# A change to a kernel

A Trainium2 kernel in raw Bass. Each change is traced through the code before it is run; then its result is given, and at the end why.

## The inputs

The reference program's inputs, by name, type and shape:

~~~text
x: float32 [8, 256, 256]
ctx_1024: float32 [8, 256, 256]
fside_Bx1xSxS2_0: float32 [8, 1, 256, 256]
L0_attn_in_proj_w: float32 [256, 1288]
L0_attn_conv_weight: float32 [768, 1, 4]
L0_attn_conv_bias: float32 [768]
L0_attn_dt_bias: float32 [8]
L0_attn_A_log: float32 [8]
L0_attn_D_param: float32 [8]
L0_attn_norm_weight: float32 [512]
L0_attn_out_proj_w: float32 [512, 256]
L0_xattn_Wq: float32 [1024, 256]
L0_xattn_Wk: float32 [1024, 256]
L0_xattn_Wv: float32 [1024, 256]
L0_xattn_Wo: float32 [256, 1024]
L0_ffn_g1: float32 [256]
L0_ffn_g2: float32 [256]
L0_ffn_wq: float32 [256, 256]
L0_ffn_wk: float32 [256, 64]
L0_ffn_wv: float32 [256, 64]
L0_ffn_wo: float32 [256, 256]
L0_ffn_gate: float32 [256, 4]
L0_ffn_w1: float32 [4, 256, 768]
L0_ffn_w2: float32 [4, 768, 256]
L0_ffn_w3: float32 [4, 256, 768]
~~~

## The kernel

This version passes the check below. Parts that the changes do not touch are left out, as marked.

~~~python
from contextlib import ExitStack
import numpy as np
import concourse.bass as bass
from concourse import mybir
F32 = mybir.dt.float32
I32 = mybir.dt.int32
FR = mybir.dt.float32r
ALU = mybir.AluOpType
ACT = mybir.ActivationFunctionType
AX_X = mybir.AxisListType.X
P = 128
B, S, D = 8, 256, 256
# ... lines 13 to 124 left out
def keep_busy(pe, bank, K, n):
    for _ in range(n):
        pe.matmul(bank[:].rearrange("p (a b) -> p a b", b=P), K["identr"][:],
                  K["identr"][:].unsqueeze(1).to_broadcast([P, GN // P, P]), start=True, stop=True)
# ... lines 129 to 241 left out
def stage_mamba(nc, ctx, g, I, W, RAWS, K, XN, XG, CX, ps, s, w, last):
    with ExitStack() as own:
# ... lines 244 to 268 left out
        upto, after = K["const"][:, C_UPTO:C_UPTO + P], K["const"][:, C_AFTER:C_AFTER + P]
# ... lines 270 to 315 left out
        def _(pe):
# ... lines 317 to 338 left out
            def front(t):
                c = t % QT
                if t == 0:
                    pe.wait_ge(s["conv_done"], CT)
                    keep_busy(pe, SM, K, 3)
# ... lines 344 to 941 left out
def stage_attention(nc, ctx, g, I, W, K, XN, XG, RAW, rows_of, ps, s, weights_in, last):
    weights, at_rows, at_out = rows_of
    with ExitStack() as own:
# ... lines 945 to 978 left out
        ident, identr = K["const"][:, C_ID:C_ID + P], K["identr"][:]
# ... lines 980 to 1050 left out
        def _(pe):
            keep_busy(pe, OB[1], K, 16)
            transposes_in(pe, xr, ident, TB, KD, s["y_normed"], s["y_turned"])
            keep_busy(pe, OB[1], K, 10)
# ... lines 1055 to 1136 left out
            keep_busy(pe, OB[1], K, 8)
# ... lines 1138 to 1140 left out
            keep_busy(pe, BB, K, 6)
# ... lines 1142 to 1186 left out
            else:
                keep_busy(pe, OB[1], K, 12)
# ... lines 1189 to 1352 left out
                if NORM <= n < NORM + GT + 5:
                    next_norm(n - NORM)
                if n - AHEAD - 2 in NEXT:
                    k = NEXT.index(n - AHEAD - 2)
                    dve.wait_ge(s["next_high"], k + 1)
                    part_low(dve, ul[:, k, :], BB[:], uh[:, k, :]).then_inc(s["next_low"], 1)
                if n >= AHEAD and n - AHEAD < NHD and not by_scalar(n - AHEAD):
                    place(n - AHEAD)
                if n - AHEAD - 1 in EVENTS:
                    scale_heads(EVENTS.index(n - AHEAD - 1))
            scale_heads(3)
            def add(t):
                dve.wait_ge(s["out_projected"], t + 1)
                dve.wait_ge(s["layer_norm_ready"], t + 1)
                dve.tensor_tensor(ln[:, t, :], ln[:, t, :], RB[t][:, 0:D], ALU.add).then_inc(s["h_ready"], 1)
            def add_x(t):
                dve.wait_ge(s["h_ready"], t + 1)
                dve.tensor_tensor(XG[:, t, :], XG[:, t, :], ln[:, t, :], ALU.add).then_inc(s["residual_added"], 1)
            def norm(hf):
                dve.wait_ge(s["h_squares"], QT * (hf + 1))
                two = slice(hf * QT, (hf + 1) * QT)
                inverse_root(dve, ch, rs[:, two], ss[:, two], D * RMS_EPS, (nt[:, 0, two], nt[:, 1, two], nt[:, 2, two]))
                for t in range(hf * QT, (hf + 1) * QT):
                    dve.tensor_scalar(xr[:, t, :], ln[:, t, :], rs[:, t:t + 1], float(D) ** 0.5,
                                      ALU.mult, ALU.mult).then_inc(s["h_normed"], 1)
            def low(hf):
                dve.wait_ge(s["h_high"], (hf + 1) * KD)
                for k in range(KD):
                    part_low(dve, half(ol, hf)[:, k, :], turned(TB[1 - hf])[:, k, :], half(oh, hf)[:, k, :],
                             K["g2"][:, k:k + 1]).then_inc(s["h_low"], 1)
            add(0)
            add(1)
            norm(0)
            add(2)
            add_x(0)
            add(3)
            add_x(1)
            norm(1)
            low(0)
            add_x(2)
            add_x(3)
            low(1)
            ch.sync()
def stage_experts(nc, ctx, I, K, W, RAW, normed_rows, out, at_stage, ps, s, stored):
    with ExitStack() as own:
        def sb(name, shape, dt=F32):
            return own.enter_context(nc.sbuf_tensor("e_" + name, shape, dt))
        wl = sb("up_low", [P, NE, KD, UP], FR), sb("down_low", [P, NE, HT, D], FR)
        wh = sb("up_high", [P, NE, KD, UP], FR), sb("down_high", [P, NE, HT, D], FR)
        assert nc.sbuf_base >= at_stage + 4 * (2 * KD * GN + GT * D)
        up_w, down_w = (wh[0], wl[0]), (wh[1], wl[1])
        tables = sb("tables", [P, C_ALL - C_N])
        iota, tok, left = (tables[:, c - C_N:c - C_N + n] for c, n in ((C_IOTA, P), (C_TOK, NT), (C_LEFT, NT)))
        lg = K["logits"]
        ex, rank, tmp, sel, comb, cum, pos, off = (sb(n, [P, NT, NE]) for n in "ex rank tmp sel comb cum pos off".split())
        mx, sm = sb("mx", [P, NT]), sb("sm", [P, NT])
        gt, eq = sb("gt", [P, NT, NE, NE]), sb("eq", [P, NT, NE, NE])
        PAD = NT // 2
        run = [sb(f"run{i}", [P, PAD + NT, NE]) for i in range(2)]
        pos_i, row_i, slot_i = (sb(n, [P, NT, NE], I32) for n in ("pos_i", "row_i", "slot_i"))
        rowf, slotf = sb("rowf", [P, NT, NE]), sb("slotf", [P, NT, NE])
        tiles_i, tiles, begin = sb("tiles_i", [P, NE], I32), sb("tiles", [P, NE]), sb("begin", [P, NE + 1])
        ch_, cl_ = sb("comb_high", [P, NT, NE], FR), sb("comb_low", [P, NT, NE], FR)
        idf, ws, past = sb("idf", [P, SW]), sb("ws", [P, SW]), sb("past", [P, SW])
        ids, which = sb("ids", [P, SW], I32), sb("which", [P, SW], I32)
        whichf = sb("whichf", [P, SW])
        xg = sb("xg", [P, 3, D])
        with ExitStack() as lists:
            in_row, in_slot, marks = (lists.enter_context(nc.sbuf_tensor("e_" + n, shape, dt)) for n, shape, dt in
                                      (("in_row", [P, 2, NT, P], FR), ("in_slot", [P, NT, SW], F32),
                                       ("marks", [P, 2, NT, 3 * SW], FR)))
        xh, xl = sb("xh", [P, 2, KD, P], FR), sb("xl", [P, 2, KD, P], FR)
        th, p3 = sb("th", [P, 2, HID]), sb("p3", [P, 2, HID])
        hh, hl = sb("hh", [P, 2, HT, P], FR), sb("hl", [P, 2, HT, P], FR)
        ys = sb("ys", [P, 2, D])
        ident = K["const"][:, C_ID:C_ID + P]
        upto, after = K["const"][:, C_UPTO:C_UPTO + P], K["const"][:, C_AFTER:C_AFTER + P]
        low_of = K["const"][:, C_LOW:C_LOW + NE * NE].rearrange("p (e j) -> p e j", e=NE)
        LG, SUMS, LIST = ps[7], ps[6], ps[5]
        UA, UB, UC, HT0, HT1, XB, DN = ps[0], ps[1], ps[2], ps[3], ps[4], ps[5], ps[6:8]
        END = HID - MID
        gathered = [s[f"gathered_{i}"] for i in range(3)]
        PIECES = [x for e in range(NE) for x in ((0, e, 0), (0, e, 1), (1, e, 0))]
        BY_VECTOR = (0, 1, 2, 3, 6, 9)
        BY_POOL = [i for i in range(len(PIECES)) if i not in BY_VECTOR]
        FIRST_LOWS = 4
        def lows(e, part):
            last = 3 * e + (1, 2)[part]
            return sum(i <= last for i in BY_VECTOR), sum(i <= last for i in BY_POOL)
        def piece(ws_, i):
            part, e, k = PIECES[i]
            return ws_[1][:, e].rearrange("p a b -> p (a b)") if part else ws_[0][:, e, k]
        block = own.enter_context(nc.Block())
        @block.sync
        def _(sp):
            sp.wait_ge(stored, 32)
            sp.dma_start(tables[:], I["const"][:, C_N:C_ALL]).then_inc(s["tables_in"], 16)
            sp.wait_ge(s["tables_in"], 16)
            sp.wait_ge(s["weights_in"], 64 * NE)
            sp.wait_ge(s["scattered"], 16 * SLOTS)
        @block.gpsimd
        def _(pool):
            def low_piece(j):
                i = BY_POOL[j]
                pool.wait_ge(s["weights_high"], i + 1)
                pool.tensor_tensor(piece(wl, i), piece(RAW, i), piece(wh, i).bitcast(F32),
                                   ALU.subtract).then_inc(s["weights_low_by_pool"], 1)
            def gather(n):
                if n >= 3:
                    pool.wait_ge(s["x_turned"], n - 2)
                pool.indirect_dma_start(xg[:, n % 3, :], None, normed_rows,
                                        bass.IndirectOffsetOnAxis(ap=ids[:, n:n + 1], axis=0)).then_inc(gathered[n % 3], 16)
            pool.wait_ge(s["slots_ready"], 1)
            for n in range(3):
                gather(n)
            low_piece(0)
            low_piece(1)
            for n in range(SLOTS):
                if n + 3 < SLOTS:
                    gather(n + 3)
                for j in range(2 * n + 2, min(2 * n + 4, len(BY_POOL))):
                    low_piece(j)
                pool.wait_ge(s["rows_scaled"], n + 1)
                if n:
                    pool.wait_ge(s["scattered"], 16 * n)
                pool.indirect_dma_start(out, bass.IndirectOffsetOnAxis(ap=ids[:, n:n + 1], axis=0), ys[:, n % 2, :], None,
                                        compute_op=ALU.add).then_inc(s["scattered"], 16)
        @block.tensor
        def _(pe):
            gate_logits(pe, LG, K, W, s["logits_ready"])
            pe.wait_ge(s["chosen"], 1)
            chosen = sel[:].rearrange("p t e -> p (t e)")
            pe.matmul(SUMS[:, 0:NT * NE], upto, chosen, start=True, stop=True)
            pe.matmul(SUMS[:, NT * NE:2 * NT * NE], upto, chosen, start=True, stop=False)
            pe.matmul(SUMS[:, NT * NE:2 * NT * NE], after, chosen, start=False, stop=True).then_inc(s["counted"], 1)
            for e in range(NE):
                pe.wait_ge(s["positions_ready"], e + 1)
                for t in range(NT):
                    ins = pe.matmul(LIST[:, 0:3 * SW], in_row[:, e % 2, t], marks[:, e % 2, t], start=e == t == 0,
                                    stop=e == NE - 1 and t == NT - 1)
                ins.then_inc(s["lists_ready"], 1)
            def turn_x(n):
                pe.wait_ge(gathered[n % 3], 16 * (n // 3 + 1))
                if n:
                    pe.wait_ge(s["x_low"], KD * n)
                for k in range(KD):
                    ins = pe.transpose(XB[:, k * P:(k + 1) * P], xg[:, n % 3, k * P:(k + 1) * P], ident)
                ins.then_inc(s["x_turned"], 1)
            def weights_ready(n, part):
                by_vector, by_pool = lows(min(n, NE - 1), part)
                if by_vector:
                    pe.wait_ge(s["weights_low_by_vector"], by_vector)
                if by_pool:
                    pe.wait_ge(s["weights_low_by_pool"], by_pool)
            def up(n, e, bank, c0, ready):
                if n < NE and c0 == 0:
                    weights_ready(n, 0)
                for k in range(KD):
                    ins = split_matmul(pe, bank[:], (xh[:, n % 2, k], xl[:, n % 2, k]),
                                       [w[:, bass.ds(e, 1), k, c0:c0 + MID].rearrange("p a b -> p (a b)") for w in up_w],
                                       k == 0, k == KD - 1)
                ins.then_inc(ready, 1)
            def turn_hidden(n):
                pe.wait_ge(s["last_ready"], n + 1)
                pe.wait_ge(s["first_ready"], n + 1)
                if n:
                    pe.wait_ge(s["hidden_low"], 2 * n)
                for m in range(HT):
                    bank, c = (HT0, m * P) if m < 4 else (HT1, (m - 4) * P)
                    ins = pe.transpose(bank[:, c:c + P], p3[:, n % 2, m * P:(m + 1) * P], ident)
                    if m in (3, HT - 1):
                        ins.then_inc(s["hidden_turned"], 1)
            def down(n, e):
                if n >= 2:
                    pe.wait_ge(s["rows_scaled"], n - 1)
                if n < NE:
                    weights_ready(n, 1)
                for m in range(HT):
                    if m in (0, 4):
                        pe.wait_ge(s["hidden_low"], 2 * n + 1 + m // 4)
                    ins = split_matmul(pe, DN[n % 2][:, 0:D], (hh[:, n % 2, m], hl[:, n % 2, m]),
                                       [w[:, bass.ds(e, 1), m, :].rearrange("p a b -> p (a b)") for w in down_w],
                                       m == 0, m == HT - 1)
                ins.then_inc(s["down_ready"], 1)
            pe.wait_ge(s["slots_ready"], 1)
            turn_x(0)
            expert = [None] * 2
            for n in range(SLOTS + 1):
                if n < SLOTS:
                    e = expert[n % 2] = pe.value_load(which[0:1, n:n + 1], min_val=0, max_val=NE - 1)
                    pe.wait_ge(s["x_low"], KD * (n + 1))
                    if n:
                        pe.wait_ge(s["first_silu"], n)
                    up(n, e, UA, 0, s["up_first"])
                if n:
                    turn_hidden(n - 1)
                if n < SLOTS:
                    up(n, e, UB, MID, s["up_last"])
                if n + 1 < SLOTS:
                    turn_x(n + 1)
                if n < SLOTS:
                    up(n, e, UC, 2 * MID, s["up_mid"])
                if n:
                    down(n - 1, expert[(n - 1) % 2])
        @block.scalar
        def _(act):
            act.wait_ge(s["logits_ready"], 1)
            act.activation(lg[:, NT - GT:NT, :], LG[:, 0:GT * NE].rearrange("p (t e) -> p t e", e=NE),
                           ACT.Copy).then_inc(s["logits_copied"], 1)
            act.wait_ge(s["logits_shifted"], 1)
            act.activation(ex[:], ex[:], ACT.Exp).then_inc(s["gate_exp"], 1)
            act.wait_ge(stored, 32)
            act.wait_ge(s["weights_in"], 64 * NE)
            for i in range(len(PIECES)):
                act.activation(piece(wh, i), piece(RAW, i), ACT.Copy).then_inc(s["weights_high"], 1)
                if i == 5:
                    act.wait_ge(s["chosen"], 2)
                    act.activation(ch_[:], comb[:], ACT.Copy).then_inc(s["weights_rounded"], 1)
            def x_high(n):
                act.wait_ge(s["x_turned"], n + 1)
                for k in range(KD):
                    part_high(act, xh[:, n % 2, k], XB[:, k * P:(k + 1) * P], K["g2"][:, k:k + 1]).then_inc(s["x_high"], 1)
            x_high(0)
            for n in range(SLOTS + 1):
                if n < SLOTS:
                    act.wait_ge(s["up_first"], n + 1)
                    act.activation(th[:, n % 2, 0:MID], UA[:], ACT.Tanh, scale=0.5).then_inc(s["first_tanh"], 1)
                if n:
                    act.wait_ge(s["hidden_turned"], 2 * n - 1)
                    if n >= 3:
                        act.wait_ge(s["down_ready"], n - 2)
                    act.activation(hh[:, (n - 1) % 2, 0:4].rearrange("p a b -> p (a b)"), HT0[:], ACT.Copy).then_inc(s["hidden_high"], 1)
                    act.wait_ge(s["hidden_turned"], 2 * n)
                    act.activation(hh[:, (n - 1) % 2, 4:HT].rearrange("p a b -> p (a b)"), HT1[:, 0:END],
                                   ACT.Copy).then_inc(s["hidden_high"], 1)
                if n < SLOTS:
                    act.wait_ge(s["up_last"], n + 1)
                    act.activation(th[:, n % 2, MID:HID], UB[:, 0:END], ACT.Tanh, scale=0.5).then_inc(s["last_tanh"], 1)
                if n + 1 < SLOTS:
                    x_high(n + 1)
        @block.vector
        def _(dve):
            ch = Chain(dve, s["chain"])
            def low_piece(j):
                i = BY_VECTOR[j]
                dve.wait_ge(s["weights_high"], i + 1)
                dve.tensor_tensor(piece(wl, i), piece(RAW, i), piece(wh, i).bitcast(F32),
                                  ALU.subtract).then_inc(s["weights_low_by_vector"], 1)
            for r in run:
                ch.then(dve.memset(r[:, 0:PAD], 0.0))
            ch.then(dve.memset(begin[:, 0:1], 1.0))
            dve.wait_ge(s["logits_copied"], 1)
            ch.link(dve.tensor_reduce(mx[:], lg[:], AX_X, ALU.max))
            dve.tensor_tensor(ex[:], lg[:], mx[:].unsqueeze(2).to_broadcast([P, NT, NE]), ALU.subtract).then_inc(s["logits_shifted"], 1)
            dve.wait_ge(s["gate_exp"], 1)
            mine = ex[:].unsqueeze(3).to_broadcast([P, NT, NE, NE])
            other = ex[:].unsqueeze(2).to_broadcast([P, NT, NE, NE])
            ch.then(dve.tensor_tensor(gt[:], other, mine, ALU.is_gt))
            ch.link(dve.tensor_tensor(eq[:], other, mine, ALU.is_equal))
            ch.link(dve.tensor_tensor(eq[:], eq[:], low_of.unsqueeze(1).to_broadcast([P, NT, NE, NE]), ALU.mult))
            ch.link(dve.tensor_tensor(gt[:], gt[:], eq[:], ALU.add))
            ch.link(dve.tensor_reduce(rank[:], gt[:], AX_X, ALU.add))
            dve.tensor_scalar(sel[:], rank[:], 1.5, None, ALU.is_lt).then_inc(s["chosen"], 1)
            ch.link(dve.scalar_tensor_tensor(out=tmp[:], in0=rank[:], scalar=1.5, in1=ex[:], op0=ALU.is_lt, op1=ALU.mult))
            ch.link(dve.tensor_reduce(sm[:], tmp[:], AX_X, ALU.add))
            ch.link(dve.reciprocal(sm[:], sm[:]))
            dve.scalar_tensor_tensor(out=comb[:], in0=tmp[:], scalar=0.5, in1=sm[:].unsqueeze(2).to_broadcast([P, NT, NE]),
                                     op0=ALU.mult, op1=ALU.mult).then_inc(s["chosen"], 1)
            dve.wait_ge(s["tables_in"], 16)
            dve.wait_ge(s["chosen"], 2)
            leftb = left.unsqueeze(2).to_broadcast([P, NT, NE])
            ch.link(dve.tensor_tensor(off[:], sel[:], leftb, ALU.mult))
            ch.then(dve.scalar_tensor_tensor(out=off[:], in0=leftb, scalar=-1.0, in1=off[:], op0=ALU.add, op1=ALU.subtract))
            dve.wait_ge(s["counted"], 1)
            sums = SUMS[:, 0:2 * NT * NE].rearrange("p (c t e) -> p c t e", c=2, e=NE)
            ch.link(dve.tensor_copy(run[0][:, PAD:], sums[:, 1]))
            ch.then(dve.tensor_tensor(cum[:], sums[:, 0], run[0][:, PAD:], ALU.subtract))
            for j in range(4):
                a, b, d = run[j % 2], run[(j + 1) % 2], 1 << j
                ch.link(dve.tensor_tensor(b[:, PAD:], a[:, PAD:], a[:, PAD - d:PAD + NT - d], ALU.add))
            every = run[0][:, PAD:]
            ch.then(dve.tensor_tensor(pos[:], every, cum[:], ALU.add))
            ch.link(dve.tensor_scalar(tiles[:], every[:, NT - 1], 1.0, float(P - 1), ALU.max, ALU.add))
            ch.then(dve.tensor_copy(tiles_i[:], tiles[:]))
            ch.link(dve.tensor_tensor(pos[:], pos[:], off[:], ALU.add))
            ch.then(dve.tensor_scalar(tiles_i[:], tiles_i[:], 7, None, ALU.logical_shift_right))
            ch.link(dve.tensor_copy(pos_i[:], pos[:]))
            ch.then(dve.tensor_scalar(row_i[:], pos_i[:], P - 1, None, ALU.bitwise_and))
            ch.then(dve.tensor_scalar(slot_i[:], pos_i[:], 7, None, ALU.logical_shift_right))
            ch.link(dve.tensor_copy(tiles[:], tiles_i[:]))
            ch.then(dve.tensor_copy(rowf[:], row_i[:]))
            ch.then(dve.tensor_copy(slotf[:], slot_i[:]))
            for e in range(NE):
                ch.link(dve.tensor_tensor(begin[:, e + 1:e + 2], begin[:, e:e + 1], tiles[:, e:e + 1], ALU.add))
            ch.then(dve.tensor_tensor(tmp[:], slotf[:], tiles[:].unsqueeze(1).to_broadcast([P, NT, NE]), ALU.is_lt))
            ch.link(dve.tensor_tensor(slotf[:], slotf[:], begin[:, 0:NE].unsqueeze(1).to_broadcast([P, NT, NE]), ALU.add))
            ch.link(dve.tensor_tensor(slotf[:], slotf[:], tmp[:], ALU.mult))
            shape = [P, NT, SW]
            numbers = iota[:, 1:SW + 1]
            dve.wait_ge(s["weights_rounded"], 1)
            ch.link(dve.tensor_tensor(cl_[:], comb[:], ch_[:].bitcast(F32), ALU.subtract))
            for e in range(NE):
                if e >= 2:
                    dve.wait_ge(s["lists_ready"], e - 1)
                ch.then(dve.tensor_tensor(in_slot[:], numbers.unsqueeze(1).to_broadcast(shape),
                                          slotf[:, :, e].unsqueeze(2).to_broadcast(shape), ALU.is_equal))
                ch.link(dve.tensor_tensor(in_row[:, e % 2], iota.unsqueeze(1).to_broadcast([P, NT, P]),
                                          rowf[:, :, e].unsqueeze(2).to_broadcast([P, NT, P]), ALU.is_equal))
                for i, v in enumerate((tok, ch_[:, :, e].bitcast(F32), cl_[:, :, e].bitcast(F32))):
                    ch.then(dve.tensor_tensor(marks[:, e % 2, :, i * SW:(i + 1) * SW], in_slot[:],
                                              v.unsqueeze(2).to_broadcast(shape), ALU.mult))
                ch.sync()
                dve.sem_inc(s["positions_ready"], 1)
            ch.link(dve.tensor_scalar(whichf[:], numbers, begin[:, 1:2], None, ALU.is_ge))
            for e in range(2, NE):
                ch.link(dve.scalar_tensor_tensor(out=whichf[:], in0=numbers, scalar=begin[:, e:e + 1], in1=whichf[:],
                                                 op0=ALU.is_ge, op1=ALU.add))
            ch.then(dve.tensor_copy(which[:], whichf[:]))
            ch.then(dve.tensor_scalar(past[:], numbers, begin[:, NE:NE + 1], tok[:, 0:1], ALU.is_ge, ALU.mult))
            dve.wait_ge(s["lists_ready"], NE)
            ch.link(dve.tensor_copy(ws[:], LIST[:, SW:2 * SW]))
            ch.then(dve.tensor_tensor(ws[:], ws[:], LIST[:, 2 * SW:3 * SW], ALU.add))
            ch.link(dve.tensor_tensor(idf[:], past[:], LIST[:, 0:SW], ALU.add))
            ch.link(dve.tensor_copy(ids[:], idf[:]))
            dve.sem_inc(s["slots_ready"], 1)
            def x_low(n):
                dve.wait_ge(s["x_high"], KD * (n + 1))
                for k in range(KD):
                    part_low(dve, xl[:, n % 2, k], XB[:, k * P:(k + 1) * P], xh[:, n % 2, k],
                             K["g2"][:, k:k + 1]).then_inc(s["x_low"], 1)
            def silu(n, bank, cols, tanh, done):
                dve.wait_ge(tanh, n + 1)
                dve.scalar_tensor_tensor(out=th[:, n % 2, cols], in0=th[:, n % 2, cols], scalar=1.0, in1=bank,
                                         op0=ALU.add, op1=ALU.mult).then_inc(done, 1)
            def gated(n, bank, cols, silu_, done):
                dve.wait_ge(silu_, n + 1)
                dve.tensor_tensor(p3[:, n % 2, cols], th[:, n % 2, cols], bank, ALU.mult).then_inc(done, 1)
            def hidden_low(n):
                for i, (bank, m) in enumerate(((HT0[:], slice(0, 4)), (HT1[:, 0:END], slice(4, HT)))):
                    dve.wait_ge(s["hidden_high"], 2 * n + i + 1)
                    part_low(dve, hl[:, n % 2, m].rearrange("p a b -> p (a b)"), bank,
                             hh[:, n % 2, m].rearrange("p a b -> p (a b)")).then_inc(s["hidden_low"], 1)
            def scale_rows(n):
                dve.wait_ge(s["down_ready"], n + 1)
                if n >= 2:
                    dve.wait_ge(s["scattered"], 16 * (n - 1))
                dve.tensor_scalar(ys[:, n % 2, :], DN[n % 2][:, 0:D], ws[:, n:n + 1], None, ALU.mult).then_inc(s["rows_scaled"], 1)
            low_piece(0)
            low_piece(1)
            x_low(0)
            low_piece(2)
            low_piece(3)
            for n in range(SLOTS + 1):
                if n < SLOTS:
                    silu(n, UA[:], slice(0, MID), s["first_tanh"], s["first_silu"])
                if n:
                    hidden_low(n - 1)
                if n < SLOTS:
                    silu(n, UB[:, 0:END], slice(MID, HID), s["last_tanh"], s["last_silu"])
                    gated(n, UB[:, END:MID], slice(MID, HID), s["last_silu"], s["last_ready"])
                if n + 1 < SLOTS:
                    x_low(n + 1)
                if n < SLOTS:
                    dve.wait_ge(s["up_mid"], n + 1)
                    gated(n, UC[:], slice(0, MID), s["first_silu"], s["first_ready"])
                if n:
                    scale_rows(n - 1)
                if n + FIRST_LOWS < len(BY_VECTOR):
                    low_piece(n + FIRST_LOWS)
            ch.sync()
SEM_A = ("early_masked context_high context_low v_projected next_ctx next_mask x_times_dt decay_rates decay_sums decays_masked dt_projected dt_copied dt_turned "
         "conv_done conv_projected z_projected conv_silu x_turned small_bank_read chunk_scores "
         "decays_exp z_gated decay_sums_half scores_decayed y_product x_decayed state_part "
         "state_product y_gated y_low y_turned residual_added out_projected conv_begun minus_abs_dt "
         "exp_dt y_high y_squares chunk_decays_exp logits_ready logits_copied den_inverted rates_chain chain")
SEM_B = ("probs_placed_by_scalar probs_placed_by_vector q_moved_even q_moved_odd k_moved_even k_moved_odd "
         "k_low_moved_even k_low_moved_odd q_low k_high v_placed_by_scalar v_placed_by_vector v_projected k_low qk_projected "
         "scores_masked scores_ready probs_exp sums_inverted probs_normalised probs_turned values_ready heads_low "
         "x_turned x_low out_projected q_high heads_high "
         "x_high chain residual_added")
SEM_C = ("next_projected first_q_built first_q_placed first_kv_built first_kv_placed v_copied next_x_in residual_added stored h_low values_cleared repeat_set qk_high qk_low built_placed scores_ready "
         "y_normed y_turned y_low qkv_projected built_ready scores_masked "
         "probs_exp probs_placed_by_scalar probs_placed_by_vector probs_turned values_ready "
         "k_turned k_copied next_normed next_low next_turned heads_scaled heads_low out_projected h_normed "
         "h_turned y_high qk_rotated next_high heads_high h_ready h_squares h_high chain layer_norm_ready")
SEM_E = ("tables_in logits_ready logits_copied logits_shifted gate_exp chain chosen counted weights_rounded "
         "positions_ready lists_ready slots_ready weights_high weights_low_by_pool weights_low_by_vector "
         "gathered_0 gathered_1 gathered_2 x_turned x_high x_low up_first up_last up_mid first_tanh last_tanh "
         "first_silu last_silu last_ready first_ready hidden_turned hidden_high hidden_low down_ready rows_scaled scattered")
def decoder_layer(nc, I, out):
    with ExitStack() as ctx:
        def sb(name, shape, dt=F32):
            return ctx.enter_context(nc.sbuf_tensor(name, shape, dt))
        ps = [ctx.enter_context(nc.psum_tensor(f"bank{i}", [P, 512], F32)) for i in range(8)]
        K = {"const": sb("const", [P, C_N]), "g2": sb("g2", [P, KD]), "logits": sb("logits", [P, NT, NE])}
        gate_high = sb("gate_high", [P, KD, NE], FR)
        at_gate_low = nc.sbuf_base
        gate = gate_high, sb("gate_low", [P, KD, NE], FR)
        normed_rows = nc.dram_tensor("normed_rows", (TOK, D), F32, kind="Internal").ap()
        at_rows, at_out = (t.rearrange("(g t p) d -> g p t d", t=GT, p=P) for t in (normed_rows, out))
        sC = semaphores(nc, ctx, "c", SEM_C)
        weights_in = ctx.enter_context(nc.semaphore("e_weights_in"))
        with ExitStack() as attn:
            sA = semaphores(nc, attn, "a", SEM_A)
            sB = semaphores(nc, attn, "b", SEM_B)
            def sb(name, shape, dt=F32):
                return attn.enter_context(nc.sbuf_tensor(name, shape, dt))
            at_weights = nc.sbuf_base
            W = {"gate": gate}
            RAWS = {"gate": nc.alloc_sbuf_tensor_at("raw_gate", [P, KD, NE], F32, offset=at_gate_low)}
            for n, shape in (("win", [P, KD, PROJ]), ("wout", [P, XT, D]), ("wq", [P, KD, XI]), ("wk", [P, KD, XI]),
                             ("wv", [P, KD, XI]), ("wo", [P, ET, D]), ("aqkv", [P, KD, AQKV]), ("awo", [P, KD, D])):
                if n == "aqkv":
                    assert nc.sbuf_base - at_weights >= 4 * NE * (KD * UP + HT * D)
                high = sb(n + "_high", shape, FR)
                RAWS[n] = nc.alloc_sbuf_tensor_at("raw_" + n, shape, F32, offset=nc.sbuf_base)
                W[n] = (high, sb(n + "_low", shape, FR))
            RAW = (nc.alloc_sbuf_tensor_at("raw_up", [P, NE, KD, UP], F32, offset=at_weights),
                   nc.alloc_sbuf_tensor_at("raw_down", [P, NE, HT, D], F32, offset=at_weights + 4 * NE * KD * UP))
            K["rope"], K["taps"], K["tapb"], K["nw"] = sb("rope", [P, QT, 3, AD // 2]), sb("taps", [P, CT, TAPS]), sb("tapb", [P, CT]), sb("nw", [P, XT])
            K["moments"], K["dd"] = sb("moments", [P, GT, 2]), sb("dd", [P, XT, P])
            K["uh"], K["ul"] = sb("uh", [P, KD, GN], FR), sb("ul", [P, KD, GN], FR)
            K["identr"] = sb("identr", [P, P], FR)
            K["g1"] = sb("g1", [P, KD])
            K["dtb"], K["alog"], K["A"], K["dpar"] = sb("dtb", [P, NH]), sb("alog", [P, NH]), sb("A", [P, NH]), sb("dpar", [P, NH])
            at_x = nc.sbuf_base
            XN, XG = sb("XN", [P, GT, D]), sb("XG", [P, GT, D])
            at_context = nc.sbuf_base
            CX = sb("context", [P, KD, GN]), sb("mask", [P, GT, S])
            assert at_x % 32 == at_context % 32 == 0
            KL = [nc.alloc_sbuf_tensor_at(f"k_low_twice{i}", [P, 2, GN], FR, offset=at)
                  for i, at in enumerate((at_context, at_x))]
            at_stage = nc.sbuf_base
            K["context"] = [nc.alloc_sbuf_tensor_at(f"context_{n}", [P, KD * GN], FR, offset=at_stage + i * 4 * KD * GN)
                            for i, n in enumerate(("high", "low"))]
# ... lines 1788 to 1827 left out
    I = {n: nc.dram_tensor(f"in_{n}", a.shape, F32, kind="ExternalInput").ap()
                           for n, a in ((n, arrays[f"in_{n}"]) for n in laid)}
# ... lines 1830 to 1833 left out
~~~

## The check

Each version is built for the chip and then run in the instruction-level simulator with its race detector on. The run must end, and the outputs must be finite and agree with the reference within bounds. A version can fail by a data race, a semaphore race, a deadlock, NaN or inf, wrong values, a read of memory that it has not written, or a refusal by the build. The simulator fills memory that was never written with NaN and refuses most reads of bytes that still belong to an earlier tile. The race detector takes semaphore waits and drains, with what follows from them, as order. Queue order serves between TensorE's matmuls and transposes, except in the row-tile case below; on another engine it does not order a compute instruction's write after an earlier compute instruction's read, whatever the distance. It also counts as data races, when nothing orders them, two engines on one PSUM bank and 32-partition quadrant, reads included; two matmuls from different row tiles of one tiling mode into one bank and quadrant; and two Pool instructions in which different Q7 cores both read or both write the same 16 partitions, the cores being counted from each operand's start partition. A wait on an engine's compute instruction covers its earlier compute instructions. Most reads of SBUF or PSUM bytes last written under another tensor's name are refused, padding included.

## Change 1, to the kernel above

~~~diff
--- before.py
+++ after.py
@@ -1480,12 +1480,16 @@
         @block.tensor
         def _(pe):
             gate_logits(pe, LG, K, W, s["logits_ready"])
+            keep_busy(pe, HT0, K, 8)
             pe.wait_ge(s["chosen"], 1)
             chosen = sel[:].rearrange("p t e -> p (t e)")
             pe.matmul(SUMS[:, 0:NT * NE], upto, chosen, start=True, stop=True)
             pe.matmul(SUMS[:, NT * NE:2 * NT * NE], upto, chosen, start=True, stop=False)
             pe.matmul(SUMS[:, NT * NE:2 * NT * NE], after, chosen, start=False, stop=True).then_inc(s["counted"], 1)
+            keep_busy(pe, HT0, K, 24)
             for e in range(NE):
+                if e:
+                    keep_busy(pe, HT0, K, 4)
                 pe.wait_ge(s["positions_ready"], e + 1)
                 for t in range(NT):
                     ins = pe.matmul(LIST[:, 0:3 * SW], in_row[:, e % 2, t], marks[:, e % 2, t], start=e == t == 0,
@@ -1534,6 +1538,7 @@
                                        [w[:, bass.ds(e, 1), m, :].rearrange("p a b -> p (a b)") for w in down_w],
                                        m == 0, m == HT - 1)
                 ins.then_inc(s["down_ready"], 1)
+            keep_busy(pe, HT0, K, 18)
             pe.wait_ge(s["slots_ready"], 1)
             turn_x(0)
             expert = [None] * 2
~~~

### Trace

1. The hunks in order.
 - Hunk 1: `keep_busy(pe, HT0, K, 8)` goes between `gate_logits` and the wait on `chosen`. It writes `HT0` = `ps[3]` and reads `K["identr"]` as both stationary and moving operand.
 - Same hunk: `keep_busy(pe, HT0, K, 24)` goes after the `counted` increment, and 4 more before each `positions_ready` wait for e ≥ 1.
 - Hunk 2: `keep_busy(pe, HT0, K, 18)` goes before the wait on `slots_ready`. No semaphore is added.

2. Does bank `ps[3]` collide with another user? In this stage it serves as `HT0`. ACT and DVE read it only behind `hidden_turned` and `hidden_high`. The first `turn_hidden(0)` comes after all the added matmuls in the PE queue, and matmuls complete in program order. Its transposes overwrite every column that is read. LG is `ps[7]`, SUMS `ps[6]`, LIST `ps[5]`, so the start flag on `ps[3]` clears nobody else's written-bits. The bank is fine within this stage.

3. Are the operands legal? `identr` is float32r [P, P], and the moving view repeats it GN // P times. The same helper with full banks is used in the earlier stages, and the output fits one 512-column bank. The form is legal; what is left is who owns the operand's bytes.

4. Where does `K["identr"]` live? `K["identr"] = sb("identr", [P, P], FR)` stands inside `with ExitStack() as attn`, where `sb` is redefined to enter `attn`. The call to `stage_experts` is left out, so the sizes must show whether `attn` is still open. PIECES holds 3 per expert and BY_VECTOR reaches index 9, so NE ≥ 4. `UA`, `UB`, `UC` cover 3 * MID columns as full banks, so MID = 512, UP = 1536, HID = 768, HT = 6. With D = 256 and KD = 2, one set `NE * (KD*UP + HT*D) * 4` is 4 * 4608 * 4 = 73,728 bytes per partition.

5. `wl` and `wh` together take 147,456 bytes. The attention weights before `aqkv` take at least 73,728 by the printed assert. The sum is 221,184, above the about 208 KiB usable that the Trainium skill's SBUF page gives. So `attn` must be closed, and the experts' tensors start at `at_weights`. This agrees with `RAW` being placed at `at_weights` in the shape order of `wl`, with the subtraction done in place.

6. Which tensor then covers `identr`? The `aqkv` assert puts `identr` at or beyond `at_weights + 73728`, past `wl`. `assert nc.sbuf_base >= at_stage + ...`, taken right after `wl` and `wh`, puts the end of `wh` beyond `at_stage`, which is above `identr`. So the 512 bytes of `identr` lie wholly inside `up_high` or `down_high`.

7. Who writes those bytes? ACT does: `act.activation(piece(wh, i), piece(RAW, i), ACT.Copy)` for i = 0..11, which covers all of `wh`. Before i = 0 ACT has waited on `logits_ready` 1, `logits_shifted` 1, `stored` 32 and `weights_in`; after i = 5 it waits on `chosen` 2.

8. Does any of these order ACT behind the first 8 added matmuls? `logits_ready` is passed to `gate_logits`, ahead of `keep_busy`. `logits_shifted` and `chosen` come from DVE; up to `chosen` DVE has waited, besides its own `chain`, only on `logits_copied` and `gate_exp`, both ACT's. `stored` and `weights_in` are DMA counts. The next PE increment, `counted`, follows the 8 matmuls, but DVE waits on it only after both `chosen` increments, and ACT takes nothing from DVE after `chosen` 2 until it has written all twelve pieces. ACT's first wait on PE after that is `x_turned`, past all of `wh`.

9. The other direction: does PE wait for ACT before the later groups? The group of 24 follows `chosen` 1, which precedes the `wh` copies. The e = 1..3 groups follow `positions_ready`, which reaches ACT through `weights_rounded` after piece 5; later pieces stay unordered. Hence the first 8 reads and the ACT write to the same SBUF bytes have no edge either way, on every schedule.

10. A second effect: the final 18, or an earlier group, may read bytes last written as `e_up_high` or `e_down_high` under the name `identr`, a refusal of kind G. Values would not suffer, since `HT0` is overwritten before use.

11. Weighing: the unordered pair of the first 8 reads and the `wh` copy over `identr` is certain, and is met when that copy is issued, which precedes any read of the replaced bytes. The stale-name read ranks next. The forecast is a data race between PE reads of `K["identr"]` and ACT's writes of `wh`.

Verdict before the run: it fails with a data race (chance of passing: 4 in 100).

### Result

The version failed with a data race.

~~~text
RaceCondition: Single-core race (core 0)
WRITE(e_up_high) without proper synchronization with prior op READ(identr) which is PE instruction #5066, but this WRITE is only synchronized with PE instructions through #5036.
Prior Instruction I-15685 :  PE Matmult out=[dt.float32@bank3_set:[[512, 128], [1, 512]]] in=[dt.float32r@identr_set:[[128, 128], [0, 4], [1, 128]], dt.float32r@identr_set:[[128, 128], [1, 128]]] start_tensor_calc=True stop_tensor_calc=True tile_size=(128, 128) tile_position=(0, 0) 
Current Instruction I-21383 : ACT Activation out=[dt.float32r@e_up_high_set+9216:[[12288, 128], [1, 1536]]] in=[dt.float32@raw_up_58_set+9216:[[12288, 128], [1, 1536]], 0, 1, 0] func=ActivationFunctionType.Copy  update:S[e_weights_high]++1
~~~

## Trying a fix

Steps 6 to 9 found this. ACT's write is piece 9: offset 9216 of `e_up_high`, 1536 elements. PE read #5066 of `identr` lies beyond #5036, ACT's last ordered PE instruction. `identr` must outlive `attn`; moving its allocation keeps every added matmul.

~~~diff
--- before.py
+++ after.py
@@ -1750,5 +1750,6 @@
             return ctx.enter_context(nc.sbuf_tensor(name, shape, dt))
         ps = [ctx.enter_context(nc.psum_tensor(f"bank{i}", [P, 512], F32)) for i in range(8)]
-        K = {"const": sb("const", [P, C_N]), "g2": sb("g2", [P, KD]), "logits": sb("logits", [P, NT, NE])}
+        K = {"const": sb("const", [P, C_N]), "g2": sb("g2", [P, KD]), "logits": sb("logits", [P, NT, NE]),
+             "identr": sb("identr", [P, P], FR)}
         gate_high = sb("gate_high", [P, KD, NE], FR)
         at_gate_low = nc.sbuf_base
@@ -1778,5 +1779,4 @@
             K["moments"], K["dd"] = sb("moments", [P, GT, 2]), sb("dd", [P, XT, P])
             K["uh"], K["ul"] = sb("uh", [P, KD, GN], FR), sb("ul", [P, KD, GN], FR)
-            K["identr"] = sb("identr", [P, P], FR)
             K["g1"] = sb("g1", [P, KD])
             K["dtb"], K["alog"], K["A"], K["dpar"] = sb("dtb", [P, NH]), sb("alog", [P, NH]), sb("A", [P, NH]), sb("dpar", [P, NH])
~~~

Allocated from `ctx`, `identr` lies below `at_weights`, so no expert tensor covers it. `at_weights`, `RAW` and `wl` move up 512 bytes together; `at_x` and `at_stage` stay, so the printed asserts still hold. The expert stage grows by 512 bytes, likely within space. A hidden conflict on `HT0` remains possible, but its first later readers wait for `hidden_turned`. A pass is likely. Chance of passing: 92 in 100.

The patched version passed the check.

The run confirms that the moved allocation cures the fault: every added matmul stays, no order is added, and the expert stage gives up 512 bytes per partition. The patched version was not run on a chip. The forecast's "likely within space" was a guess at sizes left out; the build accepted it. No `HT0` conflict was reported. The patch also rests on lines left out, the call of `stage_experts` and the users of `identr` among them; the pass is the evidence that they agree with it.

## Why change 1 failed

The rule, from the check, is that a write must be ordered, by waits or drains and what follows from them, after another engine's earlier reads of the same bytes. Before the change, the printed code of this stage never read `identr`; the body of `gate_logits` is left out, but the version before the change passed, and ACT waits for `logits_ready`, which that call is given.

On a chip the overlap exists, but the transposes overwrite all of `HT0` before ACT or DVE reads it: by the code, output values would not suffer (not run).

The trace in hindsight. Steps 5 to 8 decided it: the space sum, the overlay and the missing PE-to-ACT edge all match the message.

Step 9 is false in "The group of 24 follows `chosen` 1, which precedes the `wh` copies": pieces 0 to 5 wait on neither `chosen` value; only pieces 6 to 11 follow `chosen` 2.

Step 11 ranks the first 8 reads first; the message's pair is likely in the group of 24, the same fault. The result settles step 6's doubt: the tensor is `e_up_high`. Step 10's stale-name read was not reported; the patched version rules it out, since no expert tensor lies over `identr` any more. Steps 4 to 6 inferred the closing of `attn` from sizes, with the call left out; the name `e_up_high` bears it out.

To carry over. When a helper is called in a later stage, check in which allocation scope its SBUF operands live, and whether another engine or a DMA rewrites those bytes without being ordered after the new reads by waits or drains, even if the helper's result is thrown away.
